# A change to a kernel

A Trainium2 kernel in raw Bass for eight cores. Each change is traced through the code before it is run; then its result is given, and at the end why.

## The inputs

From the reference program:

~~~python
kernel_name = 'mk_adj_seq_d4_adj_r2_3fea8d'
~~~

The reference program's inputs, by name, type and shape, before any split over the cores:

~~~text
x: float32 [8, 1024, 256]
adj: int32 [8, 1024, 1024]
L0_gnn_ln1_g: float32 [256]
L0_gnn_ln1_b: float32 [256]
L0_gnn_ln2_g: float32 [256]
L0_gnn_ln2_b: float32 [256]
L0_gnn_wq: float32 [256, 256]
L0_gnn_bq: float32 [256]
L0_gnn_wk: float32 [256, 256]
L0_gnn_bk: float32 [256]
L0_gnn_wv: float32 [256, 256]
L0_gnn_bv: float32 [256]
L0_gnn_wo: float32 [256, 256]
L0_gnn_bo: float32 [256]
L0_gnn_w1: float32 [256, 1024]
L0_gnn_b1: float32 [1024]
L0_gnn_w2: float32 [1024, 256]
L0_gnn_b2: float32 [256]
L1_gnn_W: float32 [512, 256]
L1_gnn_b: float32 [256]
L1_gnn_gamma: float32 [256]
L1_gnn_beta: float32 [256]
L2_gnn_Wq: float32 [256, 256]
L2_gnn_Wk: float32 [256, 256]
L2_gnn_Wv: float32 [256, 256]
L2_gnn_Wo: float32 [256, 256]
L2_gnn_bo: float32 [256]
L2_gnn_gamma: float32 [256]
L2_gnn_beta: float32 [256]
L3_gnn_Wq: float32 [2, 128, 256]
L3_gnn_bq: float32 [2, 128]
L3_gnn_Wk: float32 [2, 128, 256]
L3_gnn_bk: float32 [2, 128]
L3_gnn_Wc: float32 [2, 256, 256]
L3_gnn_ln_g: float32 [2, 256]
L3_gnn_ln_b: float32 [2, 256]
~~~

## The kernel

This version passes the check below. Parts that the changes do not touch are left out, as marked.

~~~python
import concourse.bass as bass
from concourse import mybir
from contextlib import ExitStack
F32 = mybir.dt.float32
F32R = mybir.dt.float32r
I32 = mybir.dt.int32
ALU = mybir.AluOpType
ACT = mybir.ActivationFunctionType
P = 128
D = 256
DC = D // P
BIG = 1.0e30
EPS = 1.0e-5
TURNED_BEFORE = 6
DV = D + 2
class Preload:
    def __init__(self, nc, ctx, N, w1, w2, w_fold, w_dir, gamma, beta, b1, b2):
        self.mask = ctx.enter_context(nc.sbuf_tensor("mask", [P, N // P, N], F32))
        flat = self.mask[:].rearrange("p t n -> p (t n)")
# ... lines 20 to 22 left out
        self.rows = (gamma, beta, b1, b2)
        self.count = 16 * (3 + len(w_fold) + len(self.rows))
        self.col = ctx.enter_context(nc.sbuf_tensor("mlp_col", [P, 2, DC], F32))
        self.b1_col = ctx.enter_context(nc.sbuf_tensor("mlp_b1_col", [P, b1.shape[0] // P], F32))
        self.b2_row = ctx.enter_context(nc.sbuf_tensor("mlp_b2_row", [P, D], F32))
# ... lines 28 to 33 left out
    def load(self, sp):
# ... lines 35 to 37 left out
        gamma, beta, b1, b2 = self.rows
        for dst, src in ((self.col[:, 0, :], gamma), (self.col[:, 1, :], beta), (self.b1_col[:], b1)):
# ... lines 40 to 43 left out
class FirstNorm:
    def __init__(self, nc, ctx, x, z, tiles):
        def sb(name, shape):
            return ctx.enter_context(nc.sbuf_tensor(f"first_{name}", shape, F32))
        self.x, self.z, self.tiles = x, z, tiles
        self.stats, self.mean_var, self.c = sb("stats", [P, tiles, 6]), sb("mean_var", [P, tiles, 2]), sb("c", [P, 4, tiles])
        self.stats_part, self.stats_done, self.c_part, self.c_done, self.z_done = (
            nc.alloc_semaphore(name=f"first_{n}") for n in ("stats_part", "stats_done", "c_part", "c_done", "z_done"))
# ... lines 52 to 71 left out
class AttentionWeights:
    def __init__(self, nc, ctx, tag, wq, wk, wv, wo, bq, bk, bo, gamma, beta, score_scale, preload=None):
        def sb(name, shape, dt=F32):
            return ctx.enter_context(nc.sbuf_tensor(f"{tag}_{name}", shape, dt))
        self.folded = wo is not None
        self.sources, self.bq, self.bk, self.bo, self.gamma, self.beta = [wq, wk, wv] + [wo] * self.folded, bq, bk, bo, gamma, beta
        self.score_scale = score_scale
        self.preload = preload
        self.raw = preload.w_fold if preload else [sb(f"w_raw{i}", [P, DC, w.shape[1]]) for i, w in enumerate(self.sources)]
        QW = D if self.folded else P
        self.wq, self.wv = ([sb(f"{n}_{part}", [P, DC, w], F32R) for part in ("hi", "lo")] for n, w in (("wq", QW), ("wv", D)))
# ... lines 83 to 86 left out
        else:
            self.wk = [sb(f"wk_{part}", [P, DC, P], F32R) for part in ("hi", "lo")]
# ... lines 89 to 92 left out
        self.loads = (0 if preload else len(self.sources)) + 2 + (1 if self.folded else 2)
    def sync(self, sp):
        for raw, w in [] if self.preload else zip(self.raw, self.sources):
            sp.dma_start(raw[:], w.rearrange("(c p) n -> p c n", p=P)).then_inc(self.w_in, 16)
        sp.dma_start(self.gamma_row[:], self.gamma.partition_broadcast(P)).then_inc(self.w_in, 16)
        sp.dma_start(self.beta_row[:], self.beta.partition_broadcast(P)).then_inc(self.w_in, 16)
# ... lines 99 to 103 left out
    def tensor(self, pe, banks):
        pe.wait_ge(self.preload.loaded, self.preload.count)
# ... lines 106 to 112 left out
    def vector(self, dve, piece, banks=None):
# ... lines 114 to 119 left out
                                      self.score_scale if j == 0 else 1.0, None, ALU.mult).then_inc(self.w_part, 1)
            else:
                dve.tensor_scalar(self.raw[0][:], self.raw[0][:], self.score_scale, None, ALU.mult).then_inc(self.w_part, 1)
                dve.tensor_scalar(self.bqk[:, 0:1], self.bqk[:, 0:1], self.score_scale, None, ALU.mult).then_inc(self.w_part, 1)
        else:
            pairs = ([(self.w_fold[0], self.wq), (self.w_fold[1], self.wv)] if self.folded else
                     [(self.raw[0], self.wq), (self.raw[1], self.wk), (self.raw[2], self.wv)])
            full, (hi, lo) = pairs[piece - 1]
            dve.wait_ge(self.w_part, 2 * piece)
# ... lines 129 to 135 stand in the diff
    RING = 3
    QC = [DC if w.folded else 1 for w in weights]
    order = []
    for w, qc in zip(weights, QC):
# ... lines 140 to 146 stand in the diff
        return base[l] + max([i + 1 for i, f in enumerate(order[l]) if f[:len(kind)] == kind], default=0)
    def normed_by(g):
        return g // T * (T - 1) + min(g % T + 1, T - 1)
    with nc.cleanup_on_exit(), ExitStack() as ctx:
        def sb(name, shape, dt=F32):
            return ctx.enter_context(nc.sbuf_tensor(f"att_{name}", shape, dt))
        def pb(name, shape):
            return ctx.enter_context(nc.psum_tensor(f"att_{name}", shape, F32))
        def sem(name):
# ... lines 156 to 165 stand in the diff
        row_max = [sb(f"row_max{j}", [P, 1]) for j in range(2)]
        has_key = [sb(f"has_key{j}", [P, 1]) for j in range(2)]
        inv = sb("inv", [P, 2])
        y = [sb(f"y{j}", [P, D]) for j in range(2)]
        stats, mean_var = sb("stats", [P, 6]), [sb(f"mean_var{j}", [P, 2]) for j in range(2)]
        ln_c = [sb(f"ln_c{j}", [P, 4]) for j in range(2)]
        ps_s = [pb(f"ps_s{j}", [P, N]) for j in range(2)]
        ps_t = pb("ps_t", [P, N])
        ps_o = pb("ps_o", [P, HALF])
        ps_p = pb("ps_p", [P, HALF])
        ring = [ps_p[:], ps_t[:, 0:HALF], ps_t[:, HALF:2 * HALF]]
        names = ("proj_full proj_hi proj_lo ones_made score_full bias_used shifted turned exp_done prob_high prob_low_1 "
                 "prob_low_2 out_full out_read has_key_made inv_made stats_part stats_done rstd_part rstd_done normed new_part "
                 "new_done res_biased last_part last_done")
        (proj_full, proj_hi, proj_lo, ones_made, score_full, bias_used, shifted, turned, exp_done, prob_high, prob_low_1,
         prob_low_2, out_full, out_read, has_key_made, inv_made, stats_part, stats_done, rstd_part, rstd_done, normed, new_part,
         new_done, res_biased, last_part, last_done) = (sem(n) for n in names.split())
        block = ctx.enter_context(nc.Block())
        xs = [x_in, x_other]
        G = L * T
        @block.sync
        def _(sp):
            for w in weights[1:]:
                w.sync(sp)
            out_t = out[0].rearrange("(t p) d -> t p d", p=P)
            for t in range(T):
# ... lines 192 to 195 left out
                sp.dma_start(out_t[t], xs[L % 2][:, t, :]).then_inc(stored, 16)
            sp.wait_ge(stored, 16 * T)
        @block.gpsimd
        def _(pool):
            def p_low(g):
                pool.wait_ge(prob_high, 2 * g + 2)
                for k in (2, 3):
                    part = slice(k * T // 4, (k + 1) * T // 4)
                    pool.tensor_tensor(prob_lo[g % 2][:, part, :], prob[g % 2][:, part, :],
                                       prob_hi[g % 2][:, part, :].bitcast(F32), ALU.subtract).then_inc(prob_low_2, 1)
# ... lines 206 to 219 left out
            def affine(g):
                l, t = divmod(g, T)
                w, new = weights[l], xs[(l + 1) % 2][:, t, :]
# ... lines 223 to 226 left out
            for l, w in enumerate(weights):
                if w.folded:
                    pool.wait_ge(proj_full, place(l, ("X",)))
# ... lines 230 to 239 left out
        def _(act):
            def high(l, i):
                kind, n, w = order[l][i], base[l] + i, weights[l]
                act.wait_ge(proj_full, n + 1)
                ps = ring[n % RING]
                j, bias = kind[1], 0.0
                s = slice(j * HALF, (j + 1) * HALF)
                if kind[0] == "X":
                    dst, src = xT_hi[:, :, 2 * j * P:(2 * j + 2) * P], ps.rearrange("p (c n) -> p c n", c=DC)
                elif kind[0] == "Q":
                    dst, src, bias = qT_hi[:, kind[2], s], ps, 0.0 if w.folded else w.bqk[:, 0:1]
                elif kind[0] == "K":
                    dst, src, bias = kT[l][0][:, 0, s], ps, w.bqk[:, 1:2]
                else:
                    dst, src = v_hi[:, 2 * j:2 * j + 2, 0:D], ps.rearrange("p (t n) -> p t n", n=D)
                act.activation(dst, src, ACT.Identity, bias=bias).then_inc(proj_hi, 1)
            def exps(g):
                for h in range(2):
                    half = slice(h * T // 2, (h + 1) * T // 2)
# ... lines 259 to 261 left out
                    act.activation(prob[g % 2][:, half, :], ps_t[:, h * HALF:(h + 1) * HALF].rearrange("p (t n) -> p t n", n=P),
                                   ACT.Exp).then_inc(exp_done, 1)
                for h in range(2):
                    half = slice(h * T // 2, (h + 1) * T // 2)
# ... lines 266 to 272 left out
            for l in range(L):
                for i in range(EARLY if l else 0, len(order[l])):
                    high(l, i)
                exps(l * T)
                end = (l + 1) * T
                for g in range(l * T, end):
# ... lines 279 to 282 left out
                    if g >= end - EARLY and l + 1 < L:
                        high(l + 1, g - end + EARLY)
        @block.tensor
        def _(pe):
            def three(out, l_hi, l_lo, r_hi, r_lo, n, last):
                pe.matmul(out, l_hi, r_hi, start=(n == 0), stop=False)
                pe.matmul(out, l_hi, r_lo, start=False, stop=False)
                return pe.matmul(out, l_lo, r_hi, start=False, stop=(n == last))
            def fill(l, i):
                kind, n, w, j = order[l][i], base[l] + i, weights[l], order[l][i][1]
                ps = ring[n % RING]
                if n >= RING:
                    pe.wait_ge(proj_lo, n - RING + 1)
# ... lines 296 to 307 left out
                elif kind[0] == "V":
                    if 2 * j >= TURNED_BEFORE or l > 0:
                        pe.wait_ge(proj_lo, place(l, ("X", j)))
                    for r in range(2):
                        ts = slice((2 * j + r) * P, (2 * j + r + 1) * P)
# ... lines 313 to 315 left out
                else:
                    if not w.folded:
                        pe.wait_ge(w.w_part, w.steps)
                    if 4 * j + 2 >= TURNED_BEFORE or l > 0:
                        pe.wait_ge(proj_lo, place(l, ("X", 2 * j + 1)))
                    matrix = w.wq if kind[0] == "Q" else w.wk
                    ws = slice(kind[2] * P, (kind[2] + 1) * P)
                    for c in range(DC):
                        mm = three(ps, matrix[0][:, c, ws], matrix[1][:, c, ws], xT_hi[:, c, s], xT_lo[:, c, s], c, DC - 1)
                mm.then_inc(proj_full, 1)
            def scores(g):
                l, t = divmod(g, T)
                if t == 0:
                    pe.wait_ge(proj_lo, max(place(l, kind) for kind in (("X",), ("K",), ("Q", 0))))
# ... lines 330 to 338 left out
            def turn(g):
                if g % T == 0:
                    pe.wait_ge(proj_lo, base[g // T + 1])
# ... lines 342 to 361 left out
            for l in range(L):
                first, end = l * T, (l + 1) * T
                for i in range(EARLY if l else 0, len(order[l]) - 1):
                    fill(l, i)
                scores(first)
                fill(l, len(order[l]) - 1)
# ... lines 368 to 378 left out
        def _(dve):
            dve.memset(v_hi[:, :, D:D + 1].bitcast(F32), 1.0).then_inc(ones_made, 1)
            dve.memset(v_hi[:, :, D + 1:DV].bitcast(F32), 0.0).then_inc(ones_made, 1)
            dve.memset(v_lo[:, :, D:DV].bitcast(F32), 0.0).then_inc(ones_made, 1)
            inverses = 0
            def low(l, i):
                kind, n, w = order[l][i], base[l] + i, weights[l]
                dve.wait_ge(proj_hi, n + 1)
                ps = ring[n % RING]
                j, bias = kind[1], None
                s = slice(j * HALF, (j + 1) * HALF)
                if kind[0] == "X":
                    s = slice(2 * j * P, (2 * j + 2) * P)
                    dst, src, hi = xT_lo[:, :, s], ps.rearrange("p (c n) -> p c n", c=DC), xT_hi[:, :, s]
                elif kind[0] == "Q":
                    dst, src, hi = qT_lo[:, kind[2], s], ps, qT_hi[:, kind[2], s]
                    bias = None if w.folded else w.bqk[:, 0:1]
                elif kind[0] == "K":
                    dst, src, hi, bias = kT[l][1][:, 0, s], ps, kT[l][0][:, 0, s], w.bqk[:, 1:2]
                else:
                    s = slice(2 * j, 2 * j + 2)
                    dst, src, hi = v_lo[:, s, 0:D], ps.rearrange("p (t n) -> p t n", n=D), v_hi[:, s, 0:D]
                if bias is None:
                    dve.tensor_tensor(dst, src, hi.bitcast(F32), ALU.subtract).then_inc(proj_lo, 1)
                else:
                    dve.scalar_tensor_tensor(dst, src, bias, hi.bitcast(F32), ALU.add, ALU.subtract).then_inc(proj_lo, 1)
            def shift(g):
# ... lines 406 to 408 left out
                dve.tensor_tensor_reduce(score[g % 2][:], ps_s[g % 2][:], mask[:, g % T, :], 1.0, -3.0e38, ALU.add, ALU.max,
# ... lines 410 to 413 left out
            def p_low(g):
                half = slice(0, T // 2)
# ... lines 416 to 418 left out
            def finish(g):
# ... lines 420 to 426 left out
                if weights[l].folded:
# ... lines 428 to 442 left out
            def norm_last(l):
                g = (l + 1) * T - 1
                w, row, new = weights[l], y[g % 2], xs[(l + 1) % 2][:, T - 1, :]
# ... lines 446 to 448 left out
                if l + 1 < L:
                    low(l + 1, EARLY)
# ... lines 451 to 453 left out
            for l in range(L):
                first, end = l * T, (l + 1) * T
                for i in range(EARLY + 1 if l else 0, len(order[l]) - 1):
                    low(l, i)
                shift(first)
                low(l, len(order[l]) - 1)
                shift(first + 1)
                p_low(first)
                for g in range(first, end):
                    if g + 2 < end:
                        shift(g + 2)
                    if g == end - 1 and l + 1 < L:
                        low(l + 1, 1)
# ... lines 467 to 474 left out
                    if g == end - 2 and l + 1 < L:
                        low(l + 1, 0)
                    if l == 0 and g < weights[1].pieces:
                        for w in weights[1:]:
                            w.vector(dve, g)
TINY = 1.0e-13
EARLY_MASKS = 6
def make_mask(dve, mask, t):
# ... lines 483 to 489 stand in the diff
    RING = 4
    HALF = 512
    NEXT = TURNED_BEFORE // 2
    with nc.cleanup_on_exit(), ExitStack() as ctx:
        def sb(name, shape, dt=F32):
            return ctx.enter_context(nc.sbuf_tensor(f"{tag}_{name}", shape, dt))
        def pb(name, shape):
            return ctx.enter_context(nc.psum_tensor(f"{tag}_{name}", shape, F32))
        def sem(name):
            return nc.alloc_semaphore(name=f"{tag}_{name}")
        w_hi, w_lo = w_parts
# ... lines 501 to 507 stand in the diff
        kind1 = [sb(f"kind1_{j}", [P, T, P], F32R) for j in range(2)]
        kind2 = [sb(f"kind2_{j}", [P, T, P], F32R) for j in range(2)]
        cnt, inv = sb("cnt", [P, 2, 1]), sb("inv", [P, 2, 1])
        mean1, mean12, y = sb("mean1", [P, D]), sb("mean12", [P, D]), sb("y", [P, D])
        stats, mean_var, ln_c = sb("stats", [P, 6]), sb("mean_var", [P, 2]), sb("ln_c", [P, 4])
        ring = [pb(f"ring{i}", [P, HALF]) for i in range(RING)]
        ps_o = [pb(f"ps_o{i}", [P, 2, HALF]) for i in range(2)]
        names = ("rows_in kind_const_made ones_made proj_full proj_hi proj_lo kind1_made kind2_part kind2_made out_full out_read "
                 "fin_part stats_done rstd_part rstd_done normed new_part new_done mask_made")
        (rows_in, kind_const_made, ones_made, proj_full, proj_hi, proj_lo, kind1_made, kind2_part, kind2_made, out_full, out_read,
         fin_part, stats_done, rstd_part, rstd_done, normed, new_part, new_done, mask_made) = (sem(n) for n in names.split())
        adj_in = [sem(f"adj_in{j}") for j in range(2)]
        mask_in = sem("mask_in")
        adj_t = adj[0].rearrange("(t p) m -> p t m", p=P)
        block = ctx.enter_context(nc.Block())
        def parts_of(n):
# ... lines 524 to 529 stand in the diff
        @block.sync
        def _(sp):
            for dst, src in ((bias_row, bias), (gamma_row, gamma), (beta_row, beta)):
                sp.dma_start(dst[:], src.partition_broadcast(P)).then_inc(rows_in, 16)
            def load_adj(t):
                sp.dma_start(adj_sb[t % 2][:], adjT[0, t]).then_inc(adj_in[t % 2], 16)
            load_adj(0)
            load_adj(1)
            sp.dma_start(mask[:, EARLY_MASKS:T, :].bitcast(I32), adj_t[:, EARLY_MASKS:T, :]).then_inc(mask_in, 16)
# ... lines 539 to 543 left out
        def _(pool):
            pool.wait_ge(rows_in, 16 * 3)
            for t in range(T):
# ... lines 547 to 554 left out
                if t < T - 1:
                    pool.wait_ge(normed, t + 1)
                    pool.tensor_tensor(x_new[:, t, :], x_new[:, t, :], gamma_row[:], ALU.mult).then_inc(new_part, 1)
                    pool.wait_ge(new_part, t + 1)
                    pool.tensor_tensor(x_new[:, t, :], x_new[:, t, :], beta_row[:], ALU.add).then_inc(new_done, 1)
        @block.scalar
        def _(act):
            def high(n):
                ps, hi, _ = parts_of(n)
                act.wait_ge(proj_full, n + 1)
                act.activation(hi, ps, ACT.Identity).then_inc(proj_hi, 1)
# ... lines 566 to 573 left out
            def normalise(t):
                act.wait_ge(rstd_done, t + 1)
                act.activation(x_new[:, t, :], y[:], ACT.Identity, bias=ln_c[:, 2:3], scale=ln_c[:, 1:2]).then_inc(normed, 1)
            act.wait_ge(kind_const_made, 2)
            for n in range(NP):
                if n in KINDS_AT:
                    make_kind2(KINDS_AT.index(n))
                high(n)
            for t in range(T - 2):
                make_kind2(t + 2)
                normalise(t)
# ... lines 585 to 591 stand in the diff
                pe.matmul(out, l_hi, r_hi, start=(n == 0), stop=False)
                pe.matmul(out, l_hi, r_lo, start=False, stop=False)
                return pe.matmul(out, l_lo, r_hi, start=False, stop=(n == last))
            def turn(n, src, i):
                for c in range(DC):
                    for j in range(2):
                        mm = pe.transpose(ring[n % RING][:, (2 * c + j) * P:(2 * c + j + 1) * P],
                                          src[:, 2 * i + j, c * P:(c + 1) * P], ident[:])
                mm.then_inc(proj_full, 1)
            def turn_next(i):
# ... lines 602 to 607 stand in the diff
                if t >= 2:
                    pe.wait_ge(out_read, t - 1)
                for d, kind in ((0, kind1), (1, kind2)):
                    if d == 1:
                        pe.wait_ge(kind2_made, t + 1)
                    for k in range(T):
                        if t == 0 and d == 0:
                            pe.wait_ge(proj_lo, XB + k + 1)
                        pe.matmul(ps_o[j][:, d, 0:DV], kind[j][:, k, :], y_hi[:, k, d, :], start=(k == 0), stop=False)
                        mm = pe.matmul(ps_o[j][:, d, 0:DV], kind[j][:, k, :], y_lo[:, k, d, :], start=False, stop=(k == T - 1))
                mm.then_inc(out_full, 1)
            pe.wait_ge(ones_made, 3)
            for n in range(NP):
                if n >= RING:
                    pe.wait_ge(proj_lo, n - RING + 1)
                if n < XB:
                    turn(n, x_tok, n)
                else:
                    pe.wait_ge(proj_lo, (n - XB) // 2 + 1)
                    s = slice((n - XB) * P, (n - XB + 1) * P)
                    for c in range(DC):
                        mm = three(ring[n % RING][:].rearrange("p (j n) -> p j n", j=2), xT_hi[:, c, s], xT_lo[:, c, s],
                                   w_hi[:, :, c, :], w_lo[:, :, c, :], c, DC - 1)
                    mm.then_inc(proj_full, 1)
            for t in range(T - 1):
                aggregate(t)
            for i in range(NEXT - 1):
# ... lines 635 to 640 stand in the diff
            dve.memset(kind_const[:, 1:2], 1.0).then_inc(kind_const_made, 1)
            dve.memset(y_hi[:, :, :, D:D + 1].bitcast(F32), 1.0).then_inc(ones_made, 1)
            dve.memset(y_hi[:, :, :, D + 1:DV].bitcast(F32), 0.0).then_inc(ones_made, 1)
            dve.memset(y_lo[:, :, :, D:DV].bitcast(F32), 0.0).then_inc(ones_made, 1)
            def low(n):
                ps, hi, lo = parts_of(n)
                dve.wait_ge(proj_hi, n + 1)
                dve.tensor_tensor(lo, ps, hi.bitcast(F32), ALU.subtract).then_inc(proj_lo, 1)
            def make_kind1(t):
# ... lines 650 to 654 left out
            def finish(t):
# ... lines 656 to 667 left out
                dve.scalar_tensor_tensor(y[:], mean12[:], 0.0, x_tok[:, t, :], ALU.max, ALU.add).then_inc(out_read, 1)
# ... lines 669 to 672 left out
            for n in range(NP):
                if n in KINDS_AT:
                    make_kind1(KINDS_AT.index(n))
                low(n)
                if n in MASKS_AT:
                    dve.wait_ge(mask_in, 16)
                    make_mask(dve, mask, EARLY_MASKS + MASKS_AT.index(n)).then_inc(mask_made, 1)
            dve.wait_ge(rows_in, 16 * 3)
            for t in range(T):
                if t + 2 < T:
                    make_kind1(t + 2)
                if t == T - 1:
                    for i in range(NEXT - 1):
                        low(NP + i)
                finish(t)
            dve.wait_ge(stats_done, T)
            dve.scalar_tensor_tensor(y[:], y[:], mean_var[:, 0:1], gamma_row[:], ALU.subtract, ALU.mult).then_inc(fin_part, 1)
            low(NP + NEXT - 1)
# ... lines 691 to 696 stand in the diff
EARLY_TILES = 2
EDGE = 0.1
Q_PARTS, K_PARTS = (0, 0, 1), (0, 1, 0)
PARTS = len(Q_PARTS)
class HeadsBias:
    def __init__(self, nc, ctx, tag, adj, N):
        def sb(name, shape, dt=F32):
            return ctx.enter_context(nc.sbuf_tensor(f"{tag}_{name}", shape, dt))
        self.N = N
        self.adj_t = adj[0].rearrange("(t p) m -> t p m", p=P)
        self.edges = [sb(f"edges{j}", [P, N]) for j in range(2)]
        self.bias = [sb(f"bias{j}", [P, N]) for j in range(2)]
        self.adj_in = [nc.alloc_semaphore(name=f"{tag}_adj_in{j}") for j in range(2)]
        self.mask_made, self.edge_made, self.bias_made = (
            nc.alloc_semaphore(name=f"{tag}_{n}") for n in ("mask_made", "edge_made", "bias_made"))
# ... lines 712 to 716 left out
    def make_edges(self, act, g, part):
# ... lines 718 to 720 left out
        half = slice(part * self.N // 2, (part + 1) * self.N // 2)
# ... lines 722 to 726 left out
def stack_chunk(sp, stack, parts, order, landed, c, cols):
    heads = slice(c * GROUP, (c + 1) * GROUP)
    for j, part in enumerate(order):
        sp.dma_start(stack[:].bitcast(F32)[j::PARTS, heads, cols], parts[part].bitcast(F32)[:, c, cols]).then_inc(landed, 16)
def heads_project(nc, tag, consts, x_in, x_tok, qT, kT, q_stack, k_stack, qk_in, v, bias, g1, b1, wq, bq, wk, bk, wv, bv, N):
    T = N // P
    HALF = 512
    RING = 7
    SCALE = -float(HD) ** -0.5
    HT = T // 2
    XQ = 4
    SEQ = [("X", 0), ("X", 1), ("K", 0, 0), ("X", 2), ("X", 3), ("K", 0, 1), ("K", 1, 0), ("K", 1, 1), ("Q", 0, 0), ("Q", 1, 0),
           ("V", 0), ("V", 1), ("V", 2), ("V", 3), ("Q", 0, 1), ("Q", 1, 1)]
    AT = {tile: n for n, tile in enumerate(SEQ)}
    with nc.cleanup_on_exit(), ExitStack() as ctx:
        def sb(name, shape, dt=F32):
            return ctx.enter_context(nc.sbuf_tensor(f"{tag}_{name}", shape, dt))
        def sem(name):
            return nc.alloc_semaphore(name=f"{tag}_{name}")
# ... lines 746 to 756 left out
        ident, small = consts
# ... lines 758 to 760 left out
        ring = [ctx.enter_context(nc.psum_tensor(f"{tag}_ring{i}", [P, HALF], F32)) for i in range(RING)]
        ps_c = ctx.enter_context(nc.psum_tensor(f"{tag}_ps_c", [P, HALF], F32))
        names = ("vec_in bv_in ready vec_turned col_made gain_made wide_made shift_qk shift_v by_dim_made sum_made ordered qk_bias_made v_bias_made "
                 "w_scaled w_high w_split full high low stat_part stats_done rstd_part rstd_done z_done_a z_done_d")
        (vec_in, bv_in, ready, vec_turned, col_made, gain_made, wide_made, shift_qk, shift_v, by_dim_made, sum_made, ordered, qk_bias_made, v_bias_made,
         w_scaled, w_high, w_split, full, high, low, stat_part, stats_done, rstd_part, rstd_done, z_done_a, z_done_d) = (sem(n) for n in names.split())
        x_loaded = [sem(f"x_loaded{j}") for j in range(XQ)]
        w_in = [sem(f"w_in{i}") for i in range(3)]
        x_t = x_in[0].rearrange("(t p) d -> p t d", p=P)
        block = ctx.enter_context(nc.Block())
# ... lines 771 to 775 left out
        def _(sp):
            for j in range(XQ):
                part = slice(j * T // XQ, (j + 1) * T // XQ)
                sp.dma_start(x_tok[:, part, :], x_t[:, part, :]).then_inc(x_loaded[j], 16)
                if j == XQ // 2 - 1:
                    sp.dma_start(w_raw[1][:], wk.rearrange("(c p) n -> p c n", p=P)).then_inc(w_in[1], 16)
            for i, w in ((0, wq), (2, wv)):
# ... lines 783 to 786 left out
            for c in range(DC):
                sp.wait_ge(low, AT["K", c, 1] + 1)
                stack_chunk(sp, k_stack, kT, K_PARTS, qk_in[c], c, slice(0, N))
                sp.wait_ge(low, max(AT["K", c, 1], AT["Q", c, 0]) + 1)
                stack_chunk(sp, q_stack, qT, Q_PARTS, qk_in[c], c, slice(0, EARLY_TILES * P))
        @block.gpsimd
        def _(pool):
# ... lines 794 to 799 left out
            for j in range(2):
                half = slice(j * HT, (j + 1) * HT)
# ... lines 802 to 812 left out
        def _(act):
            for i, vector in enumerate((g1, b1, bq, bk)):
                act.dma_start(vec_rows[:, i, :], vector.rearrange("(c p) -> c p", p=P)).then_inc(vec_in, 16)
            def normalise(j):
                act.wait_ge(rstd_done, j + 1)
                for t in range(j * HT, j * HT + HT // 2):
                    act.activation(z[:, t, :], x_tok[:, t, :], ACT.Identity, bias=ln_c[:, 2, t:t + 1],
                                   scale=ln_c[:, 1, t:t + 1]).then_inc(z_done_a, 1)
            normalise(0)
            for n, tile in enumerate(SEQ):
                if tile == ("K", 0, 0):
                    normalise(1)
                if tile[0] == "V":
                    continue
                act.wait_ge(full, n + 1)
                if tile[0] == "X":
                    ts = slice(2 * tile[1] * P, (2 * tile[1] + 2) * P)
                    act.activation(zT_hi[:, :, ts], ring[n % RING][:].rearrange("p (c n) -> p c n", c=DC), ACT.Identity).then_inc(high, 1)
                else:
                    kind, m, k = tile
                    if k == 0 and m == 0:
                        act.wait_ge(qk_bias_made, 1 if kind == "K" else 2)
                    s = slice(k * HALF, (k + 1) * HALF)
                    act.activation((qT, kT)[kind == "K"][0][:, m, s], ring[n % RING][:], ACT.Identity,
                                   bias=qk_bias[:, int(kind == "K"), m:m + 1]).then_inc(high, 1)
                if tile == ("Q", 1, 0):
# ... lines 839 to 841 left out
        def _(pe):
            def three(out, l_hi, l_lo, r_hi, r_lo, n, last):
                pe.matmul(out, l_hi, r_hi, start=(n == 0), stop=False)
                pe.matmul(out, l_hi, r_lo, start=False, stop=False)
                return pe.matmul(out, l_lo, r_hi, start=False, stop=(n == last))
# ... lines 847 to 868 left out
            for n, tile in enumerate(SEQ):
                kind = tile[0]
                ps = ring[n % RING]
                if n >= RING:
                    pe.wait_ge(low, n - RING + 1)
# ... lines 874 to 879 left out
                elif kind == "V":
# ... lines 881 to 887 left out
                    for r in range(2):
                        t = 2 * tile[1] + r
                        ts = slice(t * P, (t + 1) * P)
# ... lines 891 to 893 left out
                else:
# ... lines 895 to 900 left out
                    pe.wait_ge(low, AT["X", 2 * k + 1] + 1)
                    ws, ts = slice(m * P, (m + 1) * P), slice(k * HALF, (k + 1) * HALF)
# ... lines 903 to 907 left out
                if tile == ("X", 3):
# ... lines 909 to 913 left out
        def _(dve):
            def statistics(j):
                tiles = range(j * HT, (j + 1) * HT)
                for t in tiles:
                    if t * XQ % T == 0:
                        dve.wait_ge(x_loaded[t * XQ // T], 16)
                    dve.bn_stats(stats[:, t, :], x_tok[:, t, :]).then_inc(stat_part, 1)
# ... lines 921 to 955 left out
            for n, tile in enumerate(SEQ):
# ... lines 957 to 972 left out
                if tile == ("V", 0):
# ... lines 974 to 977 left out
                if tile[0] == "V":
                    dve.wait_ge(full, n + 1)
                else:
                    dve.wait_ge(high, n + 1 - sum(done[0] == "V" for done in SEQ[:n]))
                if tile[0] == "X":
                    ts = slice(2 * tile[1] * P, (2 * tile[1] + 2) * P)
                    dve.tensor_tensor(zT_lo[:, :, ts], ring[n % RING][:].rearrange("p (c n) -> p c n", c=DC),
                                      zT_hi[:, :, ts].bitcast(F32), ALU.subtract).then_inc(low, 1)
                elif tile[0] == "V":
                    k = tile[1]
                    dve.tensor_tensor(v[:, 2 * k:2 * k + 2, :, :], ring[n % RING][:].rearrange("p (t h d) -> p t h d", t=2, h=H),
                                      v_bias[:].rearrange("p (h d) -> p h d", h=H).unsqueeze(1).to_broadcast([P, 2, H, HD]),
                                      ALU.add).then_inc(low, 1)
                else:
                    kind, m, k = tile
                    s = slice(k * HALF, (k + 1) * HALF)
                    hi, lo = (qT, kT)[kind == "K"]
                    if m == 0 and k == 0:
                        dve.wait_ge(qk_bias_made, 1 if kind == "K" else 2)
                    dve.scalar_tensor_tensor(lo[:, m, s], ring[n % RING][:], qk_bias[:, int(kind == "K"), m:m + 1],
                                             hi[:, m, s].bitcast(F32), ALU.add, ALU.subtract).then_inc(low, 1)
                if tile == ("Q", 1, 0):
                    bias.make_mask(dve, 0)
def heads_attend(nc, tag, consts, x_res, x_new, qT, kT, q_stack, k_stack, qk_in, v, bias, preload, first_norm, wo, bo, N):
    T = N // P
    HALF = 512
# ... lines 1004 to 1006 left out
    with nc.cleanup_on_exit(), ExitStack() as ctx:
        def sb(name, shape, dt=F32):
            return ctx.enter_context(nc.sbuf_tensor(f"{tag}_{name}", shape, dt))
        def pb(name, shape):
            return ctx.enter_context(nc.psum_tensor(f"{tag}_{name}", shape, F32))
        def sem(name):
            return nc.alloc_semaphore(name=f"{tag}_{name}")
# ... lines 1014 to 1105 left out
        def _(pe):
            def three(out, l_hi, l_lo, r_hi, r_lo, n, last):
                pe.matmul(out, l_hi, r_hi, start=(n == 0), stop=False)
                pe.matmul(out, l_hi, r_lo, start=False, stop=False)
                return pe.matmul(out, l_lo, r_hi, start=False, stop=(n == last))
# ... lines 1111 to 1122 left out
            def wait_free(*use):
# ... lines 1124 to 1126 left out
                last = slots[i - len(ps_t)]
                if last[0] == "turn":
                    pe.wait_ge((evac_a, evac_d)[last[2]], last[1] + 1)
                elif last[0] == "raw":
                    pe.wait_ge(att_done, last[1] + 1)
                elif last[0] == "att":
                    pe.wait_ge(attT_low, last[1] + 1)
                else:
                    pe.wait_ge(x_done, last[1] + 1)
# ... lines 1136 to 1197 left out
        def _(dve):
# ... lines 1199 to 1222 left out
            def add_residual(g):
                dve.wait_ge(wo_full, g + 1)
                dve.wait_ge(res_ready, 1)
                dve.tensor_tensor(x_new[:, g, :], bank("out", g)[:, 0:D], x_res[:, g, :], ALU.add).then_inc(x_done, 1)
# ... lines 1227 to 1254 left out
def mlp_layer(nc, tag, consts, x_tok, x_out, preload, following, w_dir_parts, adj, N):
    HALF = 512
    CT = HALF // P
    NC = N // HALF
    with nc.cleanup_on_exit(), ExitStack() as ctx:
        def sb(name, shape, dt=F32):
            return ctx.enter_context(nc.sbuf_tensor(f"{tag}_{name}", shape, dt))
        def pb(name, shape):
            return ctx.enter_context(nc.psum_tensor(f"{tag}_{name}", shape, F32))
        def sem(name):
            return nc.alloc_semaphore(name=f"{tag}_{name}")
# ... lines 1266 to 1269 left out
        x_c, x_new = ([x[:, c * CT:(c + 1) * CT, :] for c in range(NC)] for x in (x_tok, x_out))
# ... lines 1271 to 1289 left out
        def _(sp):
            following.sync(sp)
            for i, (split, count) in enumerate(((w1_split, 2), (w2_split, 1), (following.w_ps, 2))):
                sp.wait_ge(split, count)
                sp.dma_start(preload.mask[:, 2 * i:2 * i + 2, :].bitcast(I32), adj_t[:, 2 * i:2 * i + 2, :]).then_inc(mask_in[i], 16)
# ... lines 1295 to 1316 left out
        def _(act):
# ... lines 1318 to 1322 left out
            act.wait_ge(preload.loaded, preload.count)
# ... lines 1324 to 1344 left out
        def _(pe):
            def three(out, l_hi, l_lo, r_hi, r_lo, n, last):
                pe.matmul(out, l_hi, r_hi, start=(n == 0), stop=False)
                pe.matmul(out, l_hi, r_lo, start=False, stop=False)
                return pe.matmul(out, l_lo, r_hi, start=False, stop=(n == last))
            def turn(c):
                src = z if c else x_new[0]
# ... lines 1352 to 1358 left out
            following.tensor(pe, ps_f)
            for c in range(NC):
                pe.wait_ge(zT_low, DC * (c + 1))
                for f in range(FT):
# ... lines 1363 to 1367 left out
                    s = slice(f * P, (f + 1) * P)
                    for d in range(DC):
                        mm = three(ps_h[f % 2][:], w1_hi[:, d, s], w1_lo[:, d, s], zT_hi[:, d, :], zT_lo[:, d, :], d, DC - 1)
# ... lines 1371 to 1373 left out
                for t in range(CT):
# ... lines 1375 to 1379 left out
                    s = slice(t * P, (t + 1) * P)
                    for f in range(FT):
                        if t == 0:
                            pe.wait_ge(h_low, FT * c + f + 1)
                        mm = three(ps_o[t % 2][:, 0:D], h_hi[:, f, s], h_lo[:, f, s], w2_hi[:, f, :], w2_lo[:, f, :], f, FT - 1)
                    mm.then_inc(out_full, 1)
        @block.vector
        def _(dve):
# ... lines 1388 to 1401 left out
            dve.wait_ge(preload.loaded, preload.count)
# ... lines 1403 to 1407 left out
            for c in range(NC):
                last = c == NC - 1
                for f in range(FT):
                    if not last and f in (2, 3):
                        for t in range((f - 2) * CT // 2, (f - 1) * CT // 2):
                            dve.bn_stats(stats[:, t, :], x_c[c + 1][:, t, :]).then_inc(stat_part, 1)
                    if not last and f == 4:
# ... lines 1415 to 1426 left out
                for t in range(CT):
                    if t == 1 and not last:
                        split_low(c + 1)
                    dve.wait_ge(out_full, CT * c + t + 1)
                    dve.tensor_tensor(x_new[c][:, t, :], ps_o[t % 2][:, 0:D], x_c[c][:, t, :], ALU.add).then_inc(x_done, 1)
                    if c == 0 and t == 1:
                        following.vector(dve, 0, ps_f)
                    if c == 0 and t == 2:
                        following.vector(dve, 1)
                    if c == 0 and t == 3:
                        following.vector(dve, 2)
                    if last and t == 0:
                        dve.tensor_copy(w_dir_parts[0][:], preload.w_dir).then_inc(w_part, 1)
                    if last and t == 1:
                        dve.wait_ge(w_part, 1)
                        dve.tensor_tensor(w_dir_parts[1][:], preload.w_dir, w_dir_parts[0][:].bitcast(F32), ALU.subtract).then_inc(w_part, 1)
                    if last and 2 * t < EARLY_MASKS:
                        dve.wait_ge(mask_in[t], 16)
                        for m in (2 * t, 2 * t + 1):
                            make_mask(dve, preload.mask, m).then_inc(mask_made, 1)
def graph_net(nc, x, adj, adj_turned, ln1_g, ln1_b, ln2_g, ln2_b, wq0, bq0, wk0, bk0, wv0, bv0, wo0, bo0, w1, b1, w2, b2,
              w_dir, b_dir, gamma1, beta1, wq2, wk2, wv2, wo2, bo2, gamma2, beta2, wq3, bq3, wk3, bk3, wc3, gamma3, beta3,
              out):
    B, N, _ = x.shape
    out_stored = nc.alloc_semaphore(name="out_stored")
    T = N // P
    L, _, F = wq3.shape
    with ExitStack() as tokens:
        x_a, x_b = (tokens.enter_context(nc.sbuf_tensor(f"x_{n}", [P, T, D], F32)) for n in "ab")
        consts = [tokens.enter_context(nc.sbuf_tensor(n, [P, w], F32)) for n, w in (("ident", P), ("small", 3))]
        preload = Preload(nc, tokens, N, w1, w2, (wq2, wk2, wv2, wo2), w_dir, ln2_g, ln2_b, b1, b2)
        with ExitStack() as heads:
            qT, kT = (preload.parts(i, N) for i in range(2))
            q_stack = heads.enter_context(nc.sbuf_tensor("q_stack", [PARTS * HD, H, N], F32R))
            k_stack = heads.enter_context(nc.sbuf_tensor("k_stack", [PARTS * HD, H, N], F32R))
            v = heads.enter_context(nc.sbuf_tensor("v_heads", [P, T, H, HD], F32))
            qk_in = [nc.alloc_semaphore(name=f"qk_in{c}") for c in range(DC + 1)]
            bias = HeadsBias(nc, heads, "bias", adj, N)
            first_norm = FirstNorm(nc, heads, x_b, x_a, T // 2)
            heads_project(nc, "proj", consts, x, x_a, qT, kT, q_stack, k_stack, qk_in, v, bias, ln1_g, ln1_b, wq0, bq0, wk0, bk0, wv0, bv0, N)
            heads_attend(nc, "heads", consts, x_a, x_b, qT, kT, q_stack, k_stack, qk_in, v, bias, preload, first_norm, wo0, bo0, N)
# ... lines 1468 to 1478 stand in the diff
            "L2_gnn_Wq", "L2_gnn_Wk", "L2_gnn_Wv", "L2_gnn_Wo", "L2_gnn_bo", "L2_gnn_gamma", "L2_gnn_beta",
            "L3_gnn_Wq", "L3_gnn_bq", "L3_gnn_Wk", "L3_gnn_bk", "L3_gnn_Wc", "L3_gnn_ln_g", "L3_gnn_ln_b"]
def build_program(nc, shapes):
    args = []
    for name, (shape, dtype) in shapes.items():
        args.append(nc.dram_tensor(name, list(shape), dtype, kind="ExternalInput").ap())
    args.append(nc.dram_tensor("out", list(shapes["x"][0]), F32, kind="ExternalOutput").ap())
    graph_net(nc, *args)
def kernel(**inputs):
# ... lines 1488 to 1490 left out
    x, adj = np.asarray(inputs["x"]), np.asarray(inputs["adj"])
    B, N, _ = adj.shape
    adj_turned = adj.reshape(B, N // 128, 128, N // 128, 128).transpose(0, 1, 4, 3, 2)
# ... lines 1494 to 1499 left out
    cores = [{"x": np.ascontiguousarray(x[b:b + 1]), "adj": np.ascontiguousarray(adj[b:b + 1]),
              "adj_turned": np.ascontiguousarray(adj_turned[b:b + 1]), **shared} for b in range(B)]
# ... lines 1502 to 1505 left out
~~~

## The check

Each version is built for the chip and then run in the instruction-level simulator with its race detector on. The run must end, and the outputs must be finite and agree with the reference within bounds. A version can fail by a data race, a semaphore race, a deadlock, NaN or inf, wrong values, a read of memory that it has not written, or a refusal by the build. The simulator fills memory that was never written with NaN and refuses most reads of bytes that still belong to an earlier tile.

## Change 1, to the kernel above

~~~diff
--- before.py
+++ after.py
@@ -129,7 +129,7 @@
             dve.tensor_copy(hi[:], full[:]).then_inc(self.w_part, 1)
             dve.wait_ge(self.w_part, 2 * piece + 1)
             dve.tensor_tensor(lo[:], full[:], hi[:].bitcast(F32), ALU.subtract).then_inc(self.w_part, 1)
-def attention_layers(nc, consts, x_in, x_other, out, stored, mask, xT, weights, N):
+def attention_layers(nc, consts, x_in, x_other, out, stored, mask, xT, qT, v, weights, N):
     T = N // P
     HALF = 512
     L = len(weights)
@@ -140,7 +140,7 @@
         q0, q1 = ([("Q", h, m) for m in range(qc)] for h in range(2))
         k0, k1 = ([("K", h, 0)] * (not w.folded) for h in range(2))
         order.append([("X", 0), ("X", 1), ("X", 2)] + q0 + k0 + [("V", 0), ("V", 1), ("X", 3), ("V", 2)] + k1 + q1 + [("V", 3)])
-    order[0] = order[0][TURNED_BEFORE // 2:]
+    order[0] = [f for f in order[0] if f not in PROJECTED_BEFORE and f not in [("X", i) for i in range(TURNED_BEFORE // 2)]]
     base = [sum(len(o) for o in order[:l]) for l in range(L + 1)]
     EARLY = 2
     def place(l, kind):
@@ -156,10 +156,10 @@
             return nc.alloc_semaphore(name=f"att_{name}")
         ident, small = consts
         xT_hi, xT_lo = xT
-        qT_hi, qT_lo = sb("qT_hi", [P, DC, N], F32R), sb("qT_lo", [P, DC, N], F32R)
+        qT_hi, qT_lo = qT
         k_own = [sb(f"kT_{part}", [P, 1, N], F32R) for part in ("hi", "lo")]
         kT = [(xT_hi, xT_lo) if w.folded else k_own for w in weights]
-        v_hi, v_lo = sb("v_hi", [P, T, DV], F32R), sb("v_lo", [P, T, DV], F32R)
+        v_hi, v_lo = v
         score = [sb(f"score{j}", [P, N]) for j in range(2)]
         prob = [sb(f"prob{j}", [P, T, P]) for j in range(2)]
         prob_hi, prob_lo = ([sb(f"prob_{part}{j}", [P, T, P], F32R) for j in range(2)] for part in ("hi", "lo"))
@@ -483,7 +483,8 @@
     return dve.tensor_scalar(mask[:, t, :], mask[:, t, :].bitcast(I32), 0.0, -BIG, ALU.is_equal, ALU.mult)
 KINDS_AT = (7, 9)
 MASKS_AT = (8, 10)
-def direction_layer(nc, tag, consts, nextT, x_tok, x_new, adj, mask, adjT, w_parts, bias, gamma, beta, N):
+PROJECTED_BEFORE = [("Q", 0, 0), ("Q", 0, 1), ("V", 0), ("V", 1)]
+def direction_layer(nc, tag, consts, nextT, nextQ, nextV, following, x_tok, x_new, adj, mask, adjT, w_parts, bias, gamma, beta, N):
     T = N // P
     XB, YB = T // 2, T
     NP = XB + YB
@@ -501,7 +502,7 @@
         bias_row, gamma_row, beta_row = sb("bias_row", [P, D]), sb("gamma_row", [P, D]), sb("beta_row", [P, D])
         ident, small = consts
         kind_const = sb("kind_const", [P, 2])
-        xT_hi, xT_lo = sb("xT_hi", [P, DC, N], F32R), sb("xT_lo", [P, DC, N], F32R)
+        xT_hi, xT_lo = nextQ
         y_hi, y_lo = sb("y_hi", [P, T, 2, DV], F32R), sb("y_lo", [P, T, 2, DV], F32R)
         adj_sb = [sb(f"adj_sb{j}", [P, T, P], I32) for j in range(2)]
         off = [sb(f"off{j}", [P, T, P]) for j in range(2)]
@@ -524,6 +525,11 @@
             ps = ring[n % RING][:]
             if XB <= n < NP:
                 return ps.rearrange("p (j n) -> p j n", j=2), y_hi[:, n - XB, :, 0:D], y_lo[:, n - XB, :, 0:D]
+            if n >= NP + NEXT:
+                kind, j = PROJECTED_BEFORE[n - NP - NEXT][0], PROJECTED_BEFORE[n - NP - NEXT][-1]
+                if kind == "Q":
+                    return ps, nextQ[0][:, j, 0:HALF], nextQ[1][:, j, 0:HALF]
+                return ps.rearrange("p (t n) -> p t n", n=D), nextV[0][:, 2 * j:2 * j + 2, 0:D], nextV[1][:, 2 * j:2 * j + 2, 0:D]
             (hi, lo), i = ((xT_hi, xT_lo), n) if n < XB else (nextT, n - NP)
             s = slice(2 * i * P, (2 * i + 2) * P)
             return ps.rearrange("p (c n) -> p c n", c=DC), hi[:, :, s], lo[:, :, s]
@@ -585,7 +591,8 @@
             for i in range(NEXT - 1):
                 high(NP + i)
             normalise(T - 2)
-            high(NP + NEXT - 1)
+            for n in range(NP + NEXT - 1, NP + NEXT + len(PROJECTED_BEFORE)):
+                high(n)
         @block.tensor
         def _(pe):
             def three(out, l_hi, l_lo, r_hi, r_lo, n, last):
@@ -602,6 +609,21 @@
                 pe.wait_ge(proj_lo, NP + i - RING + 1)
                 pe.wait_ge(new_done, 2 * i + 2)
                 turn(NP + i, x_new, i)
+            def project_next(n):
+                kind, j = PROJECTED_BEFORE[n - NP - NEXT][0], PROJECTED_BEFORE[n - NP - NEXT][-1]
+                pe.wait_ge(proj_lo, max(n - RING + 1, NP + 2))
+                (hi, lo), ps = nextT, ring[n % RING]
+                if kind == "Q":
+                    ws = slice(j * P, (j + 1) * P)
+                    for c in range(DC):
+                        mm = three(ps[:], following.wq[0][:, c, ws], following.wq[1][:, c, ws], hi[:, c, 0:HALF], lo[:, c, 0:HALF], c, DC - 1)
+                else:
+                    for r in range(2):
+                        ts = slice((2 * j + r) * P, (2 * j + r + 1) * P)
+                        for c in range(DC):
+                            mm = three(ps[:, r * D:(r + 1) * D], hi[:, c, ts], lo[:, c, ts], following.wv[0][:, c, :], following.wv[1][:, c, :],
+                                       c, DC - 1)
+                mm.then_inc(proj_full, 1)
             def aggregate(t):
                 j = t % 2
                 pe.wait_ge(kind1_made, t + 1)
@@ -635,6 +657,8 @@
                 turn_next(i)
             aggregate(T - 1)
             turn_next(NEXT - 1)
+            for n in range(NP + NEXT, NP + NEXT + len(PROJECTED_BEFORE)):
+                project_next(n)
         @block.vector
         def _(dve):
             dve.memset(kind_const[:, 0:1], -2.0).then_inc(kind_const_made, 1)
@@ -691,6 +715,8 @@
             dve.wait_ge(fin_part, 5 * T + 1)
             dve.wait_ge(rstd_part, 3 * T - 1)
             dve.scalar_tensor_tensor(x_new[:, T - 1, :], y[:], ln_c[:, 1:2], beta_row[:], ALU.mult, ALU.add).then_inc(new_done, 1)
+            for n in range(NP + NEXT, NP + NEXT + len(PROJECTED_BEFORE)):
+                low(n)
 H = 8
 HD = D // H
 GROUP = P // HD
@@ -1468,11 +1494,12 @@
         fold = AttentionWeights(nc, tokens, "fold_w", wq2, wk2, wv2, wo2, None, None, bo2, gamma2, beta2, float(D) ** -0.5, preload)
         w_dir_parts = [tokens.enter_context(nc.sbuf_tensor(f"w_dir_{part}", [P, 2, DC, D], F32R)) for part in ("hi", "lo")]
         mlp_layer(nc, "mlp", consts, x_b, x_a, preload, fold, w_dir_parts, adj, N)
-        xT = [tokens.enter_context(nc.sbuf_tensor(f"xT_{part}", [P, DC, N], F32R)) for part in ("hi", "lo")]
-        direction_layer(nc, "dir", consts, xT, x_a, x_b, adj, preload.mask, adj_turned, w_dir_parts, b_dir, gamma1, beta1, N)
+        xT, qT = ([tokens.enter_context(nc.sbuf_tensor(f"{n}T_{part}", [P, DC, N], F32R)) for part in ("hi", "lo")] for n in "xq")
+        v = [tokens.enter_context(nc.sbuf_tensor(f"v_{part}", [P, T, DV], F32R)) for part in ("hi", "lo")]
+        direction_layer(nc, "dir", consts, xT, qT, v, fold, x_a, x_b, adj, preload.mask, adj_turned, w_dir_parts, b_dir, gamma1, beta1, N)
         last = [AttentionWeights(nc, tokens, f"att{k}_w", wq3[k], wk3[k], wc3[k], None, bq3[k], bk3[k], None, gamma3[k],
                                  beta3[k], float(F) ** -0.5) for k in range(L)]
-        attention_layers(nc, consts, x_b, x_a, out, out_stored, preload.mask, xT, [fold] + last, N)
+        attention_layers(nc, consts, x_b, x_a, out, out_stored, preload.mask, xT, qT, v, [fold] + last, N)
 _WEIGHTS = ["L0_gnn_ln1_g", "L0_gnn_ln1_b", "L0_gnn_ln2_g", "L0_gnn_ln2_b",
             "L0_gnn_wq", "L0_gnn_bq", "L0_gnn_wk", "L0_gnn_bk", "L0_gnn_wv", "L0_gnn_bv", "L0_gnn_wo", "L0_gnn_bo",
             "L0_gnn_w1", "L0_gnn_b1", "L0_gnn_w2", "L0_gnn_b2", "L1_gnn_W", "L1_gnn_b", "L1_gnn_gamma", "L1_gnn_beta",
~~~

### Trace

1. The diff, hunk by hunk.
   - `attention_layers` takes `qT, v` as arguments.
   - `order[0]` loses X0, X1, X2 and the four entries of `PROJECTED_BEFORE`, so `base`, `place` and `n % RING` shift.
   - `qT_hi/lo` and `v_hi/lo` become outer buffers.
   - `direction_layer` uses `nextQ` as its own xT.
   - `parts_of` gains n >= NP + NEXT.
   - ACT, PE and DVE gain four more tiles at the tail (`high`, `project_next`, `low`).
   - `graph_net` allocates `qT` and `v` in `tokens`.

2. Numbers. T = 8 (four X tiles of two token tiles each), so in `direction_layer` XB = 4, NP = 12, NEXT = 3, RING = 4. Next turns are n = 12, 13, 14; projections are n = 15 to 18: Q m=0, Q m=1, V0, V1.

3. Does a ring bank get overwritten early in `project_next`? The wait is `max(n - RING + 1, NP + 2)`.
   - n=15, ring 3: the last user is 11, needing 12; the wait is 14.
   - n=16, ring 0: the last user is 12, needing 13; the wait is 14.
   - n=17, ring 1: needs 14; the wait is 14.
   - n=18, ring 2: the last user is 14, needing 15; the wait is 15.

   All four are covered. Operands reach tokens 0 to 511, which are X0 and X1, that is lows 12 and 13, giving `proj_lo` 14. That is covered too.

4. Can the tail deadlock? DVE runs `low(12)` and `low(13)` at t = 7 before `finish(7)`, fed by PE turns issued before `aggregate(7)`. `low(14)` follows `finish(7)`, whose input `aggregate(7)` precedes the projections on PE. ACT runs `high(14)` to `high(18)` in the same order. No cycle arises.

5. `nextQ` doubles as the layer's own xT. Are its old readers finished? PE reads it for n = 4 to 11. ACT writes the Q high part only after `proj_full` >= 16, which comes after those matmuls (the Trainium skill's tensor-engine page has MATMULs completing in program order). DVE writes the low part after `proj_hi` >= 16. Both writes are ordered.

6. Shapes and contents. Q: ps [128, 512] into `nextQ[:, j, 0:HALF]`, j = m, with h = 0 in both listed entries. V: [128, 2, 256] into `nextV[:, 2j:2j+2, 0:D]`. `following.wq` and `wv` are made by `following.vector(dve, 1)` and `(dve, 2)` in `mlp_layer`. A folded Q has no bias. Columns D..DV of v are set by the memsets in `attention_layers`. The two V groups in a bank run one after the other, so the second start clears bits only of a finished group. All are legal.

7. Space. qT replaces the layer's own xT at 16384 bytes, and v adds 2 * 8 * 258 * 4 = 16512 to the direction phase. The printed tensors of that phase come to about 188.4 thousand bytes. The attention phase, with two last layers at about 14.3 thousand each, comes to about 188.2 thousand, with the same unprinted fold buffers. That phase built before, so no overflow shows unless the margin was a few hundred bytes.

8. `place` after the filter. `order[0]` is X3, V2, Q(1,0), Q(1,1), V3: five entries.
   - `scores(0)` waits on the maximum of X = 1, K = 0, Q0 = 0, so 1.
   - Q(1,*) waits for X3 at 1; V3 waits for 1; V2 needs no wait (4 < 6).
   - `turn(0)` waits for base[1] = 5, all lows of the layer.

   Layer 0 itself is consistent.

9. `base` and the ring of three. `ring = [ps_p[:], ps_t[:, 0:HALF], ps_t[:, HALF:2 * HALF]]`, indexed by `n % RING`. Old lengths: layer 0 had 9; a non-folded layer has X0 to X3, two Q, two K and four V, so 12. The old base was 0, 9, 21, all multiples of 3. New base: 0, 5, 17. Layer 1 now starts at n = 5, slot 2, and layer 2 at 17, slot 2.

10. Who uses slot 2 at that time? EARLY = 2: the first two tiles of the next layer are made during the last two g of the current one (`if g >= end - EARLY and l + 1 < L: high(l + 1, g - end + EARLY)` on ACT, and `low(l + 1, 0)` at `g == end - 2` on DVE). For l = 0 that means high(1,0) at g = 6 and high(1,1) at g = 7. Before, tile (1,0) had n = 9, slot 0, which is `ps_p`, a bank apart from the score turns. Tile (1,1) had n = 10, the first half of `ps_t`, once the last g was reached. Now tile (1,0) has n = 5, the second half of `ps_t`; tile (1,1) has n = 6, `ps_p`.

11. Is `ps_t` idle at g = 6? It holds the turned scores: `exps(g)` reads `ps_t[:, h * HALF:(h + 1) * HALF]` for h = 0, 1. ACT runs `exps(l * T)` before its g loop, so the loop's unprinted lines work one ahead, and exps(7) falls beside the iteration that makes tile (1,0). The second half of `ps_t` is thus needed by turn(7) and exps(7) around the same time as fill(1,0), high(1,0) and low(1,0).

12. Does a wait separate them? `fill` prints `if n >= RING: pe.wait_ge(proj_lo, n - RING + 1)`: for n = 5 it is 3, met early in layer 0. That wait knows previous ring tiles, not turns or exps. `turn` waits on `proj_lo` only at `g % T == 0`, for base[1] = 5, which excludes low(1,0), the sixth increment. If turn(7) comes first, the fill may overwrite scores while ACT reads them for exps(7). If the fill comes first, turn(7) may overwrite before low(1,0) reads. The bodies at lines 296-307, 342-361 and 368-378 are left out, so an unprinted exp wait cannot be excluded; the old slots needed none for tile (1,0).

13. Does tile (1,1) on `ps_p` offset this? It moves to the safe bank at g = 7, when the exps have been consumed anyway, so the move protects nothing. The same alignment recurs at layer 2, n = 17. The Trainium skill's PSUM page says two engines on one bank × quadrant collide without arbitration, so PE writing this bank while ACT reads it is also a bank conflict.

14. Weighing. The tail of `direction_layer` is properly ordered, space appears to fit and `place` holds. The ranking fault is the ring phase: a layer length of 5 moves the early tile onto a live half of `ps_t`, with no printed wait between. The forecast is a data race on that PSUM bank; wrong scores could follow, but the detector should meet the race first.

Verdict before the run: it fails with a data race (chance of passing: 20 in 100).

### Result

The version failed with a data race.

~~~text
PsumBankConflict: PSUM bank conflict (core 0): Activation READ(att_ps_t) and the earlier PE WRITE(att_ps_t) both use PSUM bank 5, partitions 0-31, and nothing orders them: the earlier instruction is PE instruction #2424 and engine Activation is only synchronized with PE instructions through #2420.
Prior Instruction I-5616 :  PE Matmult out=[dt.float32@att_ps_t_set+896:[[1024, 128], [1, 128]]] in=[dt.float32@ident_set:[[128, 128], [1, 128]], dt.float32@x_a_set+384:[[2048, 128], [1, 128]]] start_tensor_calc=True stop_tensor_calc=True is_transpose=True tile_size=(128, 128) tile_position=(0, 0)  update:S[att_proj_full]++1
Current Instruction I-4977 : ACT Activation wait:S[att_turned]>=16 out=[dt.float32@att_prob1_set+512:[[1024, 128], [1, 512]]] in=[dt.float32@att_ps_t_set+512:[[1024, 128], [1, 512]], 0, 1, 0] func=ActivationFunctionType.Exp  update:S[att_exp_done]++1
~~~

## Trying a fix

Steps 9 to 12 found it: PE #2424 transposes `x_a` into `att_ps_t` from column 896, tile n = 5 in slot 2, beside the exponential of g = 7, h = 1, ordered only through #2420. Rotating `ring` cures n = 17 too and keeps every length.

~~~diff
--- before.py
+++ after.py
@@ -174,5 +174,5 @@
         ps_o = pb("ps_o", [P, HALF])
         ps_p = pb("ps_p", [P, HALF])
-        ring = [ps_p[:], ps_t[:, 0:HALF], ps_t[:, HALF:2 * HALF]]
+        ring = [ps_t[:, 0:HALF], ps_t[:, HALF:2 * HALF], ps_p[:]]
         names = ("proj_full proj_hi proj_lo ones_made score_full bias_used shifted turned exp_done prob_high prob_low_1 "
                  "prob_low_2 out_full out_read has_key_made inv_made stats_part stats_done rstd_part rstd_done normed new_part "
~~~

Each layer-0 tile kept has n four lower than before, and the later bases 5 and 17 are both 2 modulo 3, so the rotation returns every tile to its old bank. Tile (1,0) gets `ps_p`, tile (1,1) the first half of `ps_t`. Counts and space stay the same. The risk is a left-out line that names a bank or an old count, or a later fault that the stop hid; both look small. Chance of passing: 90 in 100.

The patched version passed the check.

The run confirms that the rotated `ring` removes the conflict and that no other fault shows in the check; the patched version was not run on a chip. The patch cures the fault by placement, with no wait added. All four tiles of `PROJECTED_BEFORE` stay in `direction_layer`, so no part of the change is given up. Layer 2, at n = 17, is mended by the same line, and the printed code shows no further place.

## Why change 1 failed

The deciding rule comes from the code and the message. For a layer's first early tile the ring wait in `fill` asks for an old count (`proj_lo` >= 3 for tile (1,0)), which covers earlier ring tiles but not the last `exps` of the current layer. Unless a further wait orders the fill after `exps`, the start of a layer modulo `RING`, together with the order of `ring`, must keep its first early tile off both halves of `ps_t`, which `exps` still reads. Before the change, bases 9 and 21 gave that tile `ps_p`, and no wait was needed.

A chip would be harmed if the accesses overlap: the Trainium skill's PSUM page gives `PSUM_COLLISION` and wrong read data. Even without overlap, a fill that lands first replaces unread scores.

The trace in hindsight. Steps 9 to 12 decided it, and they hold.

Steps 11 and 12 rested partly on left-out lines: the g loops on ACT and PE and the rest of `fill` and `turn`. The message settles the doubt in step 12, since nothing orders the pair. Its order is likely the first of the two considered, with the fill landing after `turn(7)`.

Step 7's space margin depended on unprinted buffers; the build succeeded, which closes it.

The recurrence that step 13 names was not reached in the failing run. The patched version does not have it: n = 17 is still slot 2, but that slot is now `ps_p`.

To carry over. When a change removes entries from a list whose running offset picks PSUM slots by `n % RING`, recompute the slot of each tile issued early across a layer boundary. Then check whether a printed wait covers the other users of that bank.
